# Two-slot buffering of the natural-layout context in storage shared with the combine-weight rows, with earlier context loads

A Trainium2 kernel in raw Bass, reviewed for correctness before it was run.

## The reference

~~~python
import numpy as np
import jax
import jax.numpy as jnp
def _softmax(x, axis=-1):
    return jax.nn.softmax(x, axis=axis)
def _gelu(x):
    return jax.nn.gelu(x, approximate=True)
def _silu(x):
    return jax.nn.silu(x)
def _sigmoid(x):
    return jax.nn.sigmoid(x)
def _layernorm(x, axis=-1, eps=1e-05):
    m = jnp.mean(x, axis=axis, keepdims=True)
    v = jnp.var(x, axis=axis, keepdims=True)
    return (x - m) / jnp.sqrt(v + eps)
def _scatter_add(tgt, idx, src, axis=0):
    return tgt.at[idx].add(src)
def _segment_sum(src, seg, n):
    return jax.ops.segment_sum(src, seg, n)
kernel_name = 'mk_xattn_ffn_d1_seqx_r4_c1189e'
def setup_inputs(seed: int=0):
    np.random.seed(seed)
    _w = jnp.asarray
    def _rec_inputs():
        import jax
        import jax.numpy as jnp
        _rk = jax.random.key(seed)
        x = -0.0003929 + 0.9999 * jax.random.normal(jax.random.fold_in(_rk, 1), (16, 112, 256), jnp.float32)
        _lenS = 112 - jax.random.randint(jax.random.fold_in(_rk, 7), (16,), 0, max(1, 112 // 4) + 1, jnp.int32)
        _lenS2 = 375 - jax.random.randint(jax.random.fold_in(_rk, 8), (16,), 0, max(1, 375 // 4) + 1, jnp.int32)
        _ctx_1024P = jax.random.normal(jax.random.fold_in(_rk, 11), (16, 16, 256), jnp.float32)
        _ctx_1024c = jax.random.dirichlet(jax.random.fold_in(_rk, 511), 0.3 * jnp.ones((16,), jnp.float32), (16, 375))
        _ctx_1024t = jnp.einsum('bsk,bkd->bsd', _ctx_1024c, _ctx_1024P)
        _ctx_1024t = _ctx_1024t * jax.lax.rsqrt(jnp.mean(jnp.square(_ctx_1024t)) + 1e-12) * 0.953939
        ctx_1024 = 2.81802e-05 + 1.00001 * (_ctx_1024t + 0.3 * jax.random.normal(jax.random.fold_in(_rk, 611), (16, 375, 256), jnp.float32))
        return (x, ctx_1024)
    x, ctx_1024 = _rec_inputs()
    def _L0_xattn_setup():
        import jax, jax.numpy as jnp
        import numpy as np
        DIM = 256
        B, TQ, TK = (8, 512, 512)
        key = jax.random.key(seed)
        ks = jax.random.split(key, 8)
        s = 1.0 / np.sqrt(DIM)
        return {'texto': jax.random.normal(ks[0], (B, TQ, DIM), dtype=jnp.float32), 'imagen': jax.random.normal(ks[1], (B, TK, DIM), dtype=jnp.float32), 'Wq': jax.random.normal(ks[2], (DIM, DIM), dtype=jnp.float32) * s, 'bq': jnp.zeros((DIM,), dtype=jnp.float32), 'Wk': jax.random.normal(ks[3], (DIM, DIM), dtype=jnp.float32) * s, 'bk': jnp.zeros((DIM,), dtype=jnp.float32), 'Wv': jax.random.normal(ks[4], (DIM, DIM), dtype=jnp.float32) * s, 'bv': jnp.zeros((DIM,), dtype=jnp.float32)}
    _L0_xattn_all = _L0_xattn_setup()
    _L0_xattn_in = {k: v for k, v in _L0_xattn_all.items() if k in ('Wq', 'bq', 'Wk', 'bk', 'Wv', 'bv')}
    del _L0_xattn_all
    def _L0_ffn_setup():
        import jax, jax.numpy as jnp
        import numpy as np
        B, S, H = (2, 256, 256)
        E, F = (8, 1024)
        GATE_TEMP = 0.1
        key = jax.random.key(seed)
        ks = jax.random.split(key, 6)
        s_h = 1.0 / np.sqrt(H)
        s_f = 1.0 / np.sqrt(F)
        return {'hidden_states': jax.random.normal(ks[0], (B, S, H), dtype=jnp.float32), 'w_router': jax.random.normal(ks[1], (H, E), dtype=jnp.float32) * s_h, 'w_gating': jax.random.normal(ks[2], (H, E), dtype=jnp.float32) * s_h, 'w_gate': jax.random.normal(ks[3], (E, H, F), dtype=jnp.float32) * s_h, 'w_up': jax.random.normal(ks[4], (E, H, F), dtype=jnp.float32) * s_h, 'w_down': jax.random.normal(ks[5], (E, F, H), dtype=jnp.float32) * s_f}
    _L0_ffn_all = _L0_ffn_setup()
    _L0_ffn_in = {k: v for k, v in _L0_ffn_all.items() if k in ('w_router', 'w_gating', 'w_gate', 'w_up', 'w_down')}
    del _L0_ffn_all
    return {'x': x, 'ctx_1024': ctx_1024, 'L0_xattn_Wq': _L0_xattn_in['Wq'], 'L0_xattn_bq': _L0_xattn_in['bq'], 'L0_xattn_Wk': _L0_xattn_in['Wk'], 'L0_xattn_bk': _L0_xattn_in['bk'], 'L0_xattn_Wv': _L0_xattn_in['Wv'], 'L0_xattn_bv': _L0_xattn_in['bv'], 'L0_ffn_w_router': _L0_ffn_in['w_router'], 'L0_ffn_w_gating': _L0_ffn_in['w_gating'], 'L0_ffn_w_gate': _L0_ffn_in['w_gate'], 'L0_ffn_w_up': _L0_ffn_in['w_up'], 'L0_ffn_w_down': _L0_ffn_in['w_down']}
def reference(x, ctx_1024, L0_xattn_Wq, L0_xattn_bq, L0_xattn_Wk, L0_xattn_bk, L0_xattn_Wv, L0_xattn_bv, L0_ffn_w_router, L0_ffn_w_gating, L0_ffn_w_gate, L0_ffn_w_up, L0_ffn_w_down):
    import jax
    import jax.numpy as jnp
    def _L0_xattn_ref(texto, imagen, Wq, bq, Wk, bk, Wv, bv):
        import jax, jax.numpy as jnp
        import numpy as np
        DIM = 256
        B, TQ, TK = (8, 512, 512)
        q = texto @ Wq + bq
        k = imagen @ Wk + bk
        v = imagen @ Wv + bv
        scale = 1.0 / jnp.sqrt(jnp.asarray(texto.shape[-1], dtype=q.dtype))
        scores = jnp.einsum('bqd,bkd->bqk', q, k) * scale
        attn = jax.nn.softmax(scores, axis=-1)
        return jnp.einsum('bqk,bkd->bqd', attn, v)
    def _L0_ffn_ref(hidden_states, w_router, w_gating, w_gate, w_up, w_down):
        import jax, jax.numpy as jnp
        import numpy as np
        B, S, H = (2, 256, 256)
        E, F = (8, 1024)
        GATE_TEMP = 0.1
        x = hidden_states
        router_probs = jax.nn.softmax(jnp.einsum('bsh,he->bse', x, w_router), axis=-1)
        gate_weights = jax.nn.softmax(jnp.einsum('bsh,he->bse', x, w_gating) / GATE_TEMP, axis=-1)
        g = jnp.einsum('bsh,ehf->ebsf', x, w_gate)
        u = jnp.einsum('bsh,ehf->ebsf', x, w_up)
        h = jax.nn.silu(g) * u
        expert_out = jnp.einsum('ebsf,efh->ebsh', h, w_down)
        cw = router_probs * gate_weights
        cw = cw / (jnp.sum(cw, axis=-1, keepdims=True) + 1e-09)
        out = jnp.einsum('ebsh,bse->bsh', expert_out, cw)
        return out
    x = x + _L0_xattn_ref(_layernorm(x, axis=-1), ctx_1024, L0_xattn_Wq, L0_xattn_bq, L0_xattn_Wk, L0_xattn_bk, L0_xattn_Wv, L0_xattn_bv)
    x = x + _L0_ffn_ref(_layernorm(x, axis=-1), L0_ffn_w_router, L0_ffn_w_gating, L0_ffn_w_gate, L0_ffn_w_up, L0_ffn_w_down)
    return x
_drawn_inputs = setup_inputs
def setup_inputs(seed=0):
    import zlib
    import numpy as np
    out = dict(_drawn_inputs(seed))
    spreads = {'L0_xattn_bq': (0.0, 0.312), 'L0_xattn_bk': (0.0, 0.8), 'L0_xattn_bv': (0.0, 0.1)}
    factors = {}
    for name, (base, spread) in spreads.items():
        noise = np.random.default_rng([zlib.crc32(name.encode()), seed]).standard_normal(out[name].shape)
        drawn = base * np.exp(spread * noise) if base else spread * noise
        out[name] = jnp.asarray(drawn.astype(out[name].dtype))
    for name, factor in factors.items():
        out[name] = (out[name] * factor).astype(out[name].dtype)
    return out
~~~

## The kernel before

This version passed the check below.

Parts that the change does not touch are left out, as marked.

~~~python
import concourse.bass as bass
from concourse import mybir
from contextlib import ExitStack
def xattn_ffn_kernel(nc, x, ctx, wq, bq, wk, bk, wv, bv, w_router, w_gating, w_gate, w_up, w_down, out):
    fp32, fp32r = mybir.dt.float32, mybir.dt.float32r
    ALU, ACT, AX = mybir.AluOpType, mybir.ActivationFunctionType, mybir.AxisListType
    B, TQ, D = x.shape
    TK = ctx.shape[1]
    E, _, F = w_gate.shape
    P = 128
    DK = D // P
    KT = 3
    KP = TK // KT
    SK = TK + TK % 2
    PAIRS = B // 2
    TP = 2 * TQ
    T = B * TQ
    CH = 4
    TC = T // CH
    BC = B // CH
    HALVES = 2
    FH = F // HALVES
    FT = FH // P
    STEPS = HALVES * CH * FT
    LAG = 2
    HS = 4
    EARLY = 2 * FT
    SCALE = float(D) ** -0.5
    EPS = 1e-5
    TEMP = 0.1
    DMA = 16
    x_v = x.rearrange("b q d -> q b d")
    out_v = out.rearrange("b q d -> q b d")
    ctx_v = ctx.rearrange("(n two) (p t) d -> n p two (t d)", two=2, t=KT)
    gate_v = w_gate.rearrange("e (k p) (h f) -> e h p k f", p=P, h=HALVES)
    up_v = w_up.rearrange("e (k p) (h f) -> e h p k f", p=P, h=HALVES)
    down_v = w_down.rearrange("e (h t p) d -> e h p t d", p=P, h=HALVES)
    cw_dram = nc.dram_tensor("cw_dram", (E, T), fp32).ap()
    es = ExitStack()
    with es:
        def sb(name, shape, dt=fp32):
            return es.enter_context(nc.sbuf_tensor(name, shape, dt))
        def sem(name):
            return es.enter_context(nc.semaphore(name))
        def at_least(engine, semaphore, count):
            if not isinstance(count, int) or count > 0:
                engine.wait_ge(semaphore, count)
        ident = sb("ident", [P, P])
        ones = sb("ones", [P, TQ])
        eps_c = sb("eps_c", [TQ, B])
        power_c = sb("power_c", [TQ, B])
        zero_c = sb("zero_c", [TQ, B])
        b_raw = sb("b_raw", [P, 2, DK])
        b_split = sb("b_split", [P, 2, DK, 2], fp32r)
        bqk_prod = sb("bqk_prod", [P, DK])
        qbias = sb("qbias", [P, DK])
        vb_sum = sb("vb_sum", [P, DK])
        v_row = sb("v_row", [TQ, D])
        bk_cols = sb("bk_cols", [P, DK, 2, TQ], fp32r)
        c0 = sb("c0", [TQ, 1])
        m_hi = sb("m_hi", [P, DK, D], fp32r)
        m_lo = sb("m_lo", [P, DK, D], fp32r)
        wv_hi = sb("wv_hi", [P, DK, D], fp32r)
        wv_lo = sb("wv_lo", [P, DK, D], fp32r)
        wr_raw = sb("wr_raw", [P, DK, 2 * E])
        wr_hi = sb("wr_hi", [P, DK, 2 * E], fp32r)
        wr_lo = sb("wr_lo", [P, DK, 2 * E], fp32r)
        xs = sb("xs", [TQ, B, D])
        h_in_hi = sb("h_in_hi", [P, DK, T], fp32r)
        h_in_lo = sb("h_in_lo", [P, DK, T], fp32r)
        w_raw = sb("w_raw", [P, 3, DK * FH])
        w_hi = sb("w_hi", [P, HALVES, 3, DK * FH], fp32r)
        w_lo = sb("w_lo", [P, HALVES, 3, DK * FH], fp32r)
        cn_hi, cn_lo = [w[0:KP, HALVES - 1, :, :].rearrange("p a n -> p (a n)")[:, 0:4 * KT * D]
                        .rearrange("p (s b t d) -> p s b t d", s=2, b=2, t=KT) for w in (w_hi, w_lo)]
        ct_hi = sb("ct_hi", [P, 2, DK, SK], fp32r)
        ct_lo = sb("ct_lo", [P, 2, DK, SK], fp32r)
        ctx_nat = sb("ctx_nat", [KP, 2, KT * D])
        xt_hi = sb("xt_hi", [P, DK, TP], fp32r)
        xt_lo = sb("xt_lo", [P, DK, TP], fp32r)
        q_hi = sb("q_hi", [P, DK, TP], fp32r)
        q_lo = sb("q_lo", [P, DK, TP], fp32r)
        at_hi = sb("at_hi", [P, DK, TP], fp32r)
        at_lo = sb("at_lo", [P, DK, TP], fp32r)
        pt_hi = sb("pt_hi", [KP, 2, KT, TQ], fp32r)
        pt_lo = sb("pt_lo", [KP, 2, KT, TQ], fp32r)
        st_hi = sb("st_hi", [P, DK, TP], fp32r)
        st_lo = sb("st_lo", [P, DK, TP], fp32r)
        bn1 = sb("bn1", [TQ, B, 6])
        mv1 = sb("mv1", [TQ, B, 2])
        bn2 = sb("bn2", [TQ, 2, 6])
        mv2 = sb("mv2", [TQ, 2, 2])
        var1, rstd1, shift1, bias1 = (sb(n, [TQ, B]) for n in ("var1", "rstd1", "shift1", "bias1"))
        var2, rstd2, shift2, bias2 = (sb(n, [TQ, 2]) for n in ("var2", "rstd2", "shift2", "bias2"))
        q_bk = sb("q_bk", [TQ, 2])
        top = sb("top", [TQ, 2])
        top_all = sb("top_all", [TQ, 2])
        neg_top = sb("neg_top", [TQ, 2])
        mass = sb("mass", [TQ, 2])
        inv_mass = sb("inv_mass", [TQ, 2])
        logits = sb("logits", [TQ, B, 2 * E])
        lg = sb("lg", [TQ, B * 2, E])
        lg_f = lg[:, :, :].rearrange("p b e -> p (b e)")
        lg_top = sb("lg_top", [TQ, B * 2])
        lg_sum = sb("lg_sum", [TQ, B * 2])
        cw = sb("cw", [TQ, B, E])
        cw_sum = sb("cw_sum", [TQ, B])
        cw_t = sb("cw_t", [TQ, E, B])
        cw_rows = sb("cw_rows", [P, TQ])
        cw_all = sb("cw_all", [P, T])
        acc = sb("acc", [P, DK, T])
        acc_f = acc[:, :, :].rearrange("p k t -> p (k t)")
        ctx_raw = acc_f[0:KP, 0:2 * KT * D].rearrange("p (b n) -> p b n", b=2)
        at0 = 2 * KT * D
        xn = acc_f[0:TQ, at0:at0 + 2 * D].rearrange("p (b n) -> p b n", b=2)
        at0 += 2 * D
        probs = acc_f[0:TQ, at0:at0 + 2 * TK].rearrange("p (b n) -> p b n", b=2)
        at0 += 2 * TK
        mix = acc_f[0:TQ, at0:at0 + 2 * D].rearrange("p (b n) -> p b n", b=2)
        part = sb("part", [P, 2, DK, TC])
        part_f = part[:, :, :, :].rearrange("p s k t -> p (s k t)")
        q_prod = part_f[0:TQ, 5 * D:7 * D].rearrange("p (b n) -> p b n", b=2)
        xn2 = part_f[0:TQ, 0:2 * D].rearrange("p (b n) -> p b n", b=2)
        bv_all = part_f[0:TQ, 2 * D:3 * D]
        hs = sb("hs", [P, 2, HS, TC], fp32r)
        hs_f = hs[:, :, :, :].rearrange("p a s t -> p (a s t)")
        wt = [hs_f[:, i * DK * D:(i + 1) * DK * D].rearrange("p (k n) -> p k n", k=DK) for i in range(4)]
        wqt_hi, wqt_lo, wkt_hi, wkt_lo = wt
        act = sb("act", [P, 2, TC])
        hid = sb("hid", [P, 2, TC])
        wqk_raw = [w.rearrange("p s t -> p (s t)")[:, 0:DK * D].rearrange("p (k n) -> p k n", k=DK) for w in (act[:, :, :], hid[:, :, :])]
        wv_raw = part_f[:, 3 * D:(3 + DK) * D].rearrange("p (k n) -> p k n", k=DK)
        ps = es.enter_context(nc.psum_tensor("ps", [P, 8, 512], fp32))
        ps_x = ps[:, 0, 0:DK * TP].rearrange("p (k t) -> p k t", k=DK)
        ps_c = ps[:, 1:3, 0:TK]
        ps_s = [ps[0:TQ, 3 + b, 0:SK] for b in range(2)]
        ps_p = [ps[0:KP, 5 + b, 0:KT * TQ].rearrange("p (t q) -> p t q", t=KT) for b in range(2)]
        ps_a = ps[0:TQ, 6, :].rearrange("p (b n) -> p b n", b=2)
        ps_at = ps[:, 6, 0:DK * TP].rearrange("p (k t) -> p k t", k=DK)
        ps_o = ps[0:TQ, 6, :].rearrange("p (b n) -> p b n", b=2)
        ps_x2 = ps[:, 7, 0:DK * TP].rearrange("p (k t) -> p k t", k=DK)
        ps_l = ps[0:TQ, 7, DK * TP:DK * TP + 4 * E].rearrange("p (b n) -> p b n", b=2)
        ps_wt = [ps[:, 5 + i, :].rearrange("p (k n) -> p k n", k=DK) for i in range(2)]
        ps_idle = ps[0:TQ, 7, 0:2 * E * B]
        ps_m = ps[:, 3, :].rearrange("p (k n) -> p k n", k=DK)
        ps_v = ps[0:TQ, 4, 0:D]
        ps_b = ps[:, 4, D:D + 2 * DK].rearrange("p (a two) -> p a two", two=2)
        ps_c0 = ps[0:TQ, 4, D + 2 * DK:D + 2 * DK + 1]
        ps_g = [ps[:, i, 0:TC] for i in range(2)]
        ps_u = [ps[:, 2 + i, 0:TC] for i in range(2)]
        ps_d = [ps[:, 4 + 2 * i:6 + 2 * i, 0:TC] for i in range(2)]
        ps_cw = ps[:, 0, 0:TQ]
        ps_y = [ps[0:TQ, 4 + 2 * i:6 + 2 * i, :] for i in range(2)]
        x_parts = [sem(f"x_part{i}") for i in range(4)]
        weights_in, biases_in, router_in = [sem("wq_in"), sem("wk_in")], sem("biases_in"), sem("router_in")
        wv_in, bv_in = sem("wv_in"), sem("bv_in")
        zeros_set, consts_set, lg_cleared = sem("zeros_set"), sem("consts_set"), sem("lg_cleared")
        wt_ready, wt_hi_done, wt_lo_done = sem("wt_ready"), sem("wt_hi_done"), sem("wt_lo_done")
        m_ready, m_hi_done, m_lo_done = sem("m_ready"), sem("m_hi_done"), sem("m_lo_done")
        b_hi_done, b_split_done, vb_ready, vb_summed, vb_done, q_bk_done = (
            sem(n) for n in ("b_hi_done", "b_split_done", "vb_ready", "vb_summed", "vb_done", "q_bk_done"))
        wv_hi_done, wv_lo_done = sem("wv_hi_done"), sem("wv_lo_done")
# ... lines 163 to 169 left out
        stats1_done, xn_done = sem("stats1_done"), sem("xn_done")
        stats2_done, xn2_done = sem("stats2_done"), sem("xn2_done")
        top_done, top_all_done, neg_top_done, mass_inverted = sem("top_done"), sem("top_all_done"), sem("neg_top_done"), sem("mass_inverted")
        x1_done, logits_done = sem("x1_done"), sem("logits_done")
        norm_step, bias1_done, bias2_done = sem("norm_step"), sem("bias1_done"), sem("bias2_done")
        bv_added, cn_hi_done, cn_lo_done = sem("bv_added"), sem("cn_hi_done"), sem("cn_lo_done")
        ctx_in, nat_in, h_in_done = sem("ctx_in"), sem("nat_in"), sem("h_in_done")
        cw_step, lg_exp, cw_ready, cw_rows_ready, cw_rows_done, cw_stored = (
            sem(n) for n in ("cw_step", "lg_exp", "cw_ready", "cw_rows_ready", "cw_rows_done", "cw_stored"))
        cw_in = [sem(f"cw_in{c}") for c in range(CH)]
        w_in, w_hi_begun, w_hi_done, w_done = sem("w_in"), sem("w_hi_begun"), sem("w_hi_done"), sem("w_done")
        gate_ready, up_ready, down_ready = sem("gate_ready"), sem("up_ready"), sem("down_ready")
        act_done, hid_done, hid_hi_done, hid_lo_done = sem("act_done"), sem("hid_done"), sem("hid_hi_done"), sem("hid_lo_done")
        part_done, acc_done = sem("part_done"), sem("acc_done")
        y_ready, y_done, stored = sem("y_ready"), sem("y_done"), sem("stored")
        def inside(p):
            return not isinstance(p, int) or 0 <= p < PAIRS
        def three(w_high, w_low, m_high, m_low):
            return [(w_high, m_high), (w_high, m_low), (w_low, m_high)]
        def accumulate(dst, passes, first=True, last=True):
            for i, (w, m) in enumerate(passes):
                ins = nc.tensor.matmul(dst, w, m, start=first and i == 0, stop=last and i == len(passes) - 1)
            return ins
        def low(dst, src, high):
            return nc.vector.tensor_tensor(dst, src, high.bitcast(fp32), ALU.subtract)
        def half_weights(parts, half):
            gate = parts[:, half, 0, :].rearrange("p (k f) -> p k f", k=DK)
            up = parts[:, half, 1, :].rearrange("p (k f) -> p k f", k=DK)
            down = parts[:, half, 2, :].rearrange("p (t d) -> p t d", t=FT)
            return gate, up, down
        pieces = [(i, slice(j * 512, (j + 1) * 512)) for i in range(3) for j in range(DK * FH // 512)]
        block = es.enter_context(nc.Block())
        @block.sync
        def _(sp):
            for i, src in enumerate((wq, wk)):
                sp.dma_start(wqk_raw[i], src.rearrange("(k p) n -> p k n", p=P)).then_inc(weights_in[i], DMA)
            sp.dma_start(xs[:, 0:2, :], x_v[:, 0:2, :]).then_inc(x_parts[0], DMA)
            with nc.allow_non_contiguous_dma("a few short rows"):
                for i, src in enumerate((bq, bk)):
                    sp.dma_start(b_raw[:, i, :], src.rearrange("(k p) -> p k", p=P)).then_inc(biases_in, DMA)
            sp.dma_start(ctx_raw, ctx_v[0]).then_inc(ctx_in, DMA)
            sp.dma_start(xs[:, 2:4, :], x_v[:, 2:4, :]).then_inc(x_parts[1], DMA)
            sp.dma_start(bv_all, bv[None, :].broadcast_to((TQ, D))).then_inc(bv_in, DMA)
            sp.dma_start(wv_raw, wv.rearrange("(k p) n -> p k n", p=P)).then_inc(wv_in, DMA)
            with nc.allow_non_contiguous_dma("a few short rows"):
                for i, src in enumerate((w_router, w_gating)):
                    sp.dma_start(wr_raw[:, :, i * E:(i + 1) * E], src.rearrange("(k p) n -> p k n", p=P)).then_inc(router_in, DMA)
            sp.dma_start(xs[:, 4:8, :], x_v[:, 4:8, :]).then_inc(x_parts[2], DMA)
            def load_ctx(p):
                sp.wait_ge(ct_ready, 2 * p)
                sp.dma_start(ctx_raw, ctx_v[p]).then_inc(ctx_in, DMA)
            def load_nat(p):
                sp.wait_ge(cn_lo_done, 2 * p)
                sp.dma_start(ctx_nat[:], ctx_v[p]).then_inc(nat_in, DMA)
            def keep_input(p):
                sp.wait_ge(st_hi_done, p + 1)
                sp.wait_ge(st_lo_done, p + 1)
                sp.dma_start(h_in_hi[:, :, bass.ds(p * TP, TP)].bitcast(fp32), st_hi[:, :, :].bitcast(fp32)).then_inc(h_in_done, DMA)
                sp.dma_start(h_in_lo[:, :, bass.ds(p * TP, TP)].bitcast(fp32), st_lo[:, :, :].bitcast(fp32)).then_inc(h_in_done, DMA)
            def load_weights(e, half):
                at_least(sp, w_done, 2 * e + half)
                for i, v in enumerate((gate_v, up_v)):
                    sp.dma_start(w_raw[:, i, :].rearrange("p (k f) -> p k f", k=DK), v[e, half]).then_inc(w_in, DMA)
                sp.dma_start(w_raw[:, 2, :].rearrange("p (t d) -> p t d", t=FT), down_v[e, half]).then_inc(w_in, DMA)
            def load_cw(e, c):
                sp.dma_start(cw_all[:, c * TC:(c + 1) * TC],
                             cw_dram[e, c * TC:(c + 1) * TC][None, :].broadcast_to((P, TC))).then_inc(cw_in[c], DMA)
            sp.dma_start(ctx_nat[:], ctx_v[0]).then_inc(nat_in, DMA)
            sp.dma_start(xs[:, 8:B, :], x_v[:, 8:B, :]).then_inc(x_parts[3], DMA)
            load_ctx(1)
            load_weights(0, 0)
            load_ctx(2)
            load_nat(1)
            load_ctx(3)
            load_nat(2)
            with sp.Fori(2, PAIRS - 2) as p:
                load_ctx(p + 2)
                load_nat(p + 1)
                keep_input(p - 2)
            load_nat(PAIRS - 1)
            load_weights(0, 1)
            for p in range(PAIRS - 4, PAIRS):
                keep_input(p)
            sp.wait_ge(cw_rows_done, 1)
            sp.dma_start(cw_dram.rearrange("e (b t) -> (e b) t", t=TQ), cw_rows[:, :]).then_inc(cw_stored, DMA)
            sp.wait_ge(cw_stored, DMA)
            for c in range(CH):
                load_cw(0, c)
            with sp.Fori(0, E - 1) as e:
                load_weights(e + 1, 0)
                load_weights(e + 1, 1)
                for c in range(CH):
                    sp.wait_ge(part_done, 2 * CH * e + CH + c + 1)
                    load_cw(e + 1, c)
            for c in range(CH):
                sp.wait_ge(y_done, c + 1)
                sp.dma_start(out_v[:, c * BC:(c + 1) * BC, :], xs[:, c * BC:(c + 1) * BC, :]).then_inc(stored, DMA)
            sp.wait_ge(stored, DMA * CH)
        @block.gpsimd
        def _(pool):
            nc.gpsimd.memset(ident[:], 0.0).then_inc(zeros_set, 1)
            nc.gpsimd.memset(eps_c[:], EPS)
            nc.gpsimd.memset(power_c[:], -0.5)
            nc.gpsimd.memset(zero_c[:], 0.0)
            nc.gpsimd.memset(ones[:], 1.0)
            if SK > TK:
                for t in (ct_hi, ct_lo):
                    nc.gpsimd.memset(t[:, :, :, TK:SK].bitcast(fp32), 0.0)
            pool.wait_ge(zeros_set, 1)
            nc.gpsimd.affine_select(out=ident[:], in_=ident[:], compare_op=ALU.not_equal, fill=1.0, base=0,
                                    pattern=[[-1, P]], channel_multiplier=1).then_inc(consts_set, 1)
            pool.wait_ge(consts_set, 1)
            def norm_terms(mv, var, root, shift, bias, n, steps, done):
                nc.gpsimd.tensor_tensor(var, mv[:, :, 1], eps_c[:, 0:n], ALU.add).then_inc(norm_step, 1)
                pool.wait_ge(norm_step, steps + 1)
                nc.gpsimd.tensor_tensor(root, var, power_c[:, 0:n], ALU.pow).then_inc(norm_step, 1)
                pool.wait_ge(norm_step, steps + 2)
                nc.gpsimd.tensor_tensor(shift, mv[:, :, 0], root, ALU.mult).then_inc(norm_step, 1)
                pool.wait_ge(norm_step, steps + 3)
                nc.gpsimd.tensor_tensor(bias, zero_c[:, 0:n], shift, ALU.subtract).then_inc(done, 1)
            def norm2_terms(p, steps):
                pool.wait_ge(stats2_done, p + 1)
                norm_terms(mv2[:], var2[:], rstd2[:], shift2[:], bias2[:], 2, steps, bias2_done)
            def low_ctx(p):
                for b in range(2):
                    pool.wait_ge(cn_hi_done, 2 * p + b + 1)
                    nc.gpsimd.tensor_tensor(cn_lo[:, bass.ds(p % 2, 1), b, :, :], ctx_nat[:, b, :].rearrange("p (s t d) -> p s t d", s=1, t=KT),
                                            cn_hi[:, bass.ds(p % 2, 1), b, :, :].bitcast(fp32), ALU.subtract).then_inc(cn_lo_done, 1)
            def add_bv(p):
                pool.wait_ge(xn_done, p + 1)
                for b in range(2):
                    rows = xs[:, bass.ds(2 * p + b, 1), :]
                    ins = nc.gpsimd.tensor_tensor(rows, rows, bv_all[:, None, :], ALU.add)
                ins.then_inc(bv_added, 1)
            def low_weights(e, half, some=pieces):
                n = 2 * e + half
                pool.wait_ge(w_hi_done if some[-1] == pieces[-1] else w_hi_begun, n + 1)
                for i, s in some:
                    ins = nc.gpsimd.tensor_tensor(w_lo[:, half, i, s], w_raw[:, i, s], w_hi[:, half, i, s].bitcast(fp32), ALU.subtract)
                if some[-1] == pieces[-1]:
                    ins.then_inc(w_done, 1)
            def pair(p):
                if inside(p - 2):
                    norm2_terms(p - 2, 3 * (p + 2))
                if inside(p + 1):
                    add_bv(p + 1)
                if inside(p):
                    low_ctx(p)
            def norm1_terms(i, rows, stats):
                pool.wait_ge(stats1_done, stats)
                norm_terms(mv1[:, rows], var1[:, rows], rstd1[:, rows], shift1[:, rows], bias1[:, rows],
                           rows.stop - rows.start, 3 * i, bias1_done)
            norm1_terms(0, slice(0, 2), 1)
            norm1_terms(1, slice(2, 4), 2)
            norm1_terms(2, slice(4, 8), 4)
            pool.wait_ge(bv_in, DMA)
            add_bv(0)
            pair(0)
            low_weights(0, 0, pieces[:3])
            pair(1)
            norm1_terms(3, slice(8, B), 6)
            norm2_terms(0, 12)
            low_weights(0, 0, pieces[3:])
            add_bv(3)
            low_ctx(2)
            with pool.Fori(3, PAIRS - 2) as p:
                pair(p)
            for p in range(PAIRS - 2, PAIRS + 2):
                pair(p)
            def add_part(k, c):
                pool.wait_ge(part_done, k + 1)
                at_least(pool, acc_done, k - 2 * CH + 1)
                a = acc[:, :, c * TC:(c + 1) * TC]
                nc.gpsimd.tensor_tensor(a, a, part[:, c % 2, :, :], ALU.add).then_inc(acc_done, 1)
            def expert(e, first=False, last=False):
                if not first:
                    add_part(2 * CH * e - 1, CH - 1)
                low_weights(e, 1)
                if not first:
# ... lines 349 to 356 left out
                expert(e)
            expert(E - 1, last=True)
        @block.scalar
        def _(sc):
            def norm1(p):
                for b in range(2):
                    i = bass.ds(2 * p + b, 1)
                    ins = nc.scalar.activation(xn[:, b, :], xs[:, i, :], ACT.Identity, bias=bias1[:, i], scale=rstd1[:, i])
                ins.then_inc(xn_done, 1)
            def norm2(p):
                sc.wait_ge(bias2_done, p + 1)
                for b in range(2):
                    ins = nc.scalar.activation(xn2[:, b, :], xs[:, bass.ds(2 * p + b, 1), :], ACT.Identity,
                                               bias=bias2[:, b:b + 1], scale=rstd2[:, b:b + 1])
                ins.then_inc(xn2_done, 1)
            def xt_high(p):
                sc.wait_ge(xt_ready, p + 1)
                nc.scalar.copy(xt_hi[:], ps_x).then_inc(xt_hi_done, 1)
            def ct_high(p, b):
                sc.wait_ge(ct_ready, 2 * p + b + 1)
                nc.scalar.copy(ct_hi[:, b, :, 0:TK], ps_c).then_inc(ct_hi_done, 1)
            def q_high(p):
                sc.wait_ge(q_ready, p + 1)
                for j in range(DK):
                    ins = nc.scalar.activation(q_hi[:, j, :], ps_x[:, j, :], ACT.Identity, bias=qbias[:, j:j + 1])
                ins.then_inc(q_hi_done, 1)
            def exponentials(p):
                sc.wait_ge(neg_top_done, p + 1)
                for b in range(2):
                    nc.scalar.activation(probs[:, b, :], ps_s[b][:, 0:TK], ACT.Exp, bias=neg_top[:, b:b + 1],
                                         accum_out=mass[:, b:b + 1]).then_inc(probs_done, 1)
            def pt_high(p, b):
                sc.wait_ge(pt_ready, 2 * p + b + 1)
                nc.scalar.copy(pt_hi[:, b, :, :], ps_p[b]).then_inc(pt_hi_done, 1)
            def normalise(p):
                sc.wait_ge(mix_ready, p + 1)
                sc.wait_ge(mass_inverted, p + 1)
                for b in range(2):
                    ins = nc.scalar.activation(mix[:, b, :], ps_a[:, b, :], ACT.Identity, scale=inv_mass[:, b:b + 1])
                ins.then_inc(mix_done, 1)
            def at_high(p):
                sc.wait_ge(at_ready, p + 1)
                nc.scalar.copy(at_hi[:], ps_at).then_inc(at_hi_done, 1)
            def st_high(p):
                sc.wait_ge(x2t_ready, p + 1)
                at_least(sc, h_in_done, 2 * DMA * p)
                nc.scalar.copy(st_hi[:], ps_x2).then_inc(st_hi_done, 1)
            def cn_high(p):
                sc.wait_ge(nat_in, DMA * (p + 1))
                at_least(sc, mix_ready, p - 1)
                for b in range(2):
                    nc.scalar.copy(cn_hi[:, bass.ds(p % 2, 1), b, :, :],
                                   ctx_nat[:, b, :].rearrange("p (s t d) -> p s t d", s=1, t=KT)).then_inc(cn_hi_done, 1)
            def high_weights(e, half, some=pieces):
                n = 2 * e + half
                sc.wait_ge(w_in, 3 * DMA * (n + 1))
                at_least(sc, down_ready, CH * (n - 1))
                for i, s in some:
                    ins = nc.scalar.copy(w_hi[:, half, i, s], w_raw[:, i, s])
                ins.then_inc(w_hi_done if some[-1] == pieces[-1] else w_hi_begun, 1)
            def activate(e, s):
                n = STEPS * e + s
                sc.wait_ge(gate_ready, n + 1)
                at_least(sc, hid_done, n - 1)
                nc.scalar.activation(act[:, s % 2, :], ps_g[s % 2], ACT.Silu).then_inc(act_done, 1)
                sc.wait_ge(hid_done, n + 1)
                nc.scalar.copy(hs[:, 0, s % HS, :], hid[:, s % 2, :]).then_inc(hid_hi_done, 1)
            for i, hi in enumerate((wqt_hi, wkt_hi)):
                sc.wait_ge(wt_ready, i + 1)
                nc.scalar.copy(hi, ps_wt[i]).then_inc(wt_hi_done, 1)
            sc.wait_ge(bias1_done, 1)
            norm1(0)
            sc.wait_ge(m_ready, 1)
            nc.scalar.mul(m_hi[:], ps_m, SCALE).then_inc(m_hi_done, 1)
            xt_high(0)
            ct_high(0, 0)
            sc.wait_ge(vb_done, 1)
            q_high(0)
            sc.wait_ge(bias1_done, 2)
            sc.wait_ge(q_bk_done, 1)
            norm1(1)
            ct_high(0, 1)
            sc.wait_ge(wv_in, DMA)
            nc.scalar.copy(wv_hi[:], wv_raw).then_inc(wv_hi_done, 1)
            sc.wait_ge(router_in, 2 * DMA)
            nc.scalar.copy(wr_hi[:], wr_raw[:]).then_inc(wv_hi_done, 1)
            def pair(p):
                if inside(p - 1):
                    pt_high(p - 1, 0)
                    pt_high(p - 1, 1)
                if inside(p + 1):
                    xt_high(p + 1)
                second = isinstance(p, int) and p == 1
                if inside(p) and not second:
                    cn_high(p)
                if inside(p + 1):
                    ct_high(p + 1, 0)
                if second:
                    cn_high(p)
                if inside(p - 2):
                    norm2(p - 2)
                if inside(p):
                    exponentials(p)
                if inside(p - 1):
                    normalise(p - 1)
# ... lines 462 to 481 left out
            pair(1)
            with sc.Fori(2, PAIRS - 2) as p:
                pair(p)
            for p in range(PAIRS - 2, PAIRS):
                pair(p)
            last_pair = PAIRS - 1
            pt_high(last_pair, 0)
            pt_high(last_pair, 1)
# ... lines 490 to 517 left out
        def _(ve):
# ... lines 519 to 565 left out
            def residual1(p):
                ve.wait_ge(o_ready, p + 1)
                ve.wait_ge(bv_added, p + 1)
                rows = xs[:, bass.ds(2 * p, 2), :]
                nc.vector.tensor_tensor(rows, rows, ps_o, ALU.add).then_inc(x1_done, 1)
            def stats2(p):
                nc.vector.drain()
                for b in range(2):
                    ins = nc.vector.bn_stats(bn2[:, b, :], xs[:, bass.ds(2 * p + b, 1), :])
                nc.vector.drain()
                for b in range(2):
                    ins = nc.vector.bn_aggr(mv2[:, b, :], bn2[:, b, :])
                ins.then_inc(stats2_done, 1)
            def keep_logits(p):
                ve.wait_ge(logits_ready, p + 1)
                nc.vector.tensor_copy(logits[:, bass.ds(2 * p, 2), :], ps_l).then_inc(logits_done, 1)
            def hidden(e, s):
                n = STEPS * e + s
                ve.wait_ge(act_done, n + 1)
                ve.wait_ge(up_ready, n + 1)
                at_least(ve, hid_hi_done, n - 1)
                nc.vector.tensor_tensor(hid[:, s % 2, :], act[:, s % 2, :], ps_u[s % 2], ALU.mult).then_inc(hid_done, 1)
                ve.wait_ge(hid_hi_done, n + 1)
# ... lines 589 to 658 left out
            pair(1)
            with ve.Fori(2, PAIRS - 2) as p:
                pair(p)
            for p in range(PAIRS - 2, PAIRS):
                pair(p)
            last_pair = PAIRS - 1
            invert_mass(last_pair)
            pt_low(last_pair, 0)
# ... lines 667 to 680 left out
            lv = logits[:, :, :].rearrange("p b (two e) -> p (b two) e", two=2)
            ve.wait_ge(logits_done, PAIRS)
            nc.vector.tensor_reduce(lg_top[:], lv, AX.X, ALU.max).then_inc(cw_step, 1)
            ve.wait_ge(cw_step, 1)
# ... lines 685 to 707 left out
            def expert(e, first=False, last=False):
                for s in range(EARLY if first else 0, STEPS + (LAG if last else 0)):
# ... lines 710 to 712 left out
                    if turn is not None:
# ... lines 714 to 718 left out
                        if not fresh:
                            at_least(ve, acc_done, k - 2 - CH + 1)
                        dst = acc[:, :, c * TC:(c + 1) * TC] if fresh else part[:, c % 2, :, :]
                        nc.vector.tensor_tensor(dst, ps_d[c % 2], cw_all[:, None, c * TC:(c + 1) * TC].broadcast_to((P, DK, TC)),
                                                ALU.mult).then_inc(part_done, 1)
                        if last and i == 2 * CH - 1:
# ... lines 725 to 740 left out
        def _(pe):
            def transpose_norm(p):
                pe.wait_ge(xn_done, p + 1)
                at_least(pe, q_lo_done, p)
                for b in range(2):
                    for k in range(DK):
                        ins = nc.tensor.transpose(ps_x[:, k, b * TQ:(b + 1) * TQ], xn[:, b, k * P:(k + 1) * P], ident[0:TQ, 0:TQ])
                ins.then_inc(xt_ready, 1)
            def transpose_ctx(p, b):
                pe.wait_ge(ctx_in, DMA * (p + 1))
                at_least(pe, ct_lo_done, 2 * p + b)
                for k in range(DK):
                    for t in range(KT):
                        at = t * D + k * P
                        ins = nc.tensor.transpose(ps_c[:, k, t * KP:(t + 1) * KP], ctx_raw[:, b, at:at + P], ident[0:KP, 0:KP])
                ins.then_inc(ct_ready, 1)
            def queries(p):
# ... lines 758 to 770 left out
            def transpose_probs(p, b):
                pe.wait_ge(probs_done, 2 * p + b + 1)
                if b == 1:
                    at_least(pe, x1_done, p)
                for t in range(KT):
                    ins = nc.tensor.transpose(ps_p[b][:, t, :], probs[:, b, t * KP:(t + 1) * KP], ident[0:TQ, 0:TQ])
                ins.then_inc(pt_ready, 1)
            def mix_ctx(p):
                pe.wait_ge(pt_lo_done, 2 * p + 2)
                pe.wait_ge(cn_lo_done, 2 * p + 2)
                for b in range(2):
                    ins = accumulate(ps_a[:, b, :], [x for t in range(KT) for x in
                                                     three(pt_hi[:, b, t, :], pt_lo[:, b, t, :], cn_hi[:, p % 2, b, t, :], cn_lo[:, p % 2, b, t, :])])
                ins.then_inc(mix_ready, 1)
            def transpose_mix(p):
# ... lines 786 to 797 left out
            def transpose_norm2(p):
                pe.wait_ge(xn2_done, p + 1)
                at_least(pe, logits_done, p)
                for b in range(2):
                    for k in range(DK):
# ... lines 803 to 842 left out
            def pair(p):
# ... lines 844 to 870 left out
                if not inside(p + 1):
                    pe.wait_ge(probs_done, 2 * PAIRS - 1)
                    gate_up(0, 1)
                if inside(p - 1):
# ... lines 875 to 879 left out
            def gate_up(e, s, first=False):
# ... lines 881 to 887 left out
                if first and half == 0 and f == 0:
                    pe.wait_ge(h_in_done, 2 * DMA * PAIRS // CH * (c + 1))
                if first and s == EARLY:
                    pe.wait_ge(cw_rows_done, 1)
                at_least(pe, act_done, n - 1)
                accumulate(ps_g[s % 2], [t for k in range(DK) for t in
                                         three(gate_hi[:, k, cols], gate_lo[:, k, cols], h_in_hi[:, k, toks], h_in_lo[:, k, toks])]
                           ).then_inc(gate_ready, 1)
                at_least(pe, hid_done, n - 1)
                accumulate(ps_u[s % 2], [t for k in range(DK) for t in
                                         three(up_hi[:, k, cols], up_lo[:, k, cols], h_in_hi[:, k, toks], h_in_lo[:, k, toks])]
                           ).then_inc(up_ready, 1)
            def down(e, i, last=False):
# ... lines 901 to 904 left out
                if f == 0:
                    at_least(pe, part_done, 2 * CH * e + i // FT - 1)
                    if last and half == HALVES - 1 and c >= 2:
                        pe.wait_ge(y_done, c - 1)
# ... lines 909 to 930 left out
            pair(1)
            with pe.Fori(2, PAIRS - 2) as p:
                pair(p)
            for p in range(PAIRS - 2, PAIRS):
                pair(p)
            last_pair = PAIRS - 1
            transpose_probs(last_pair, 0)
            gate_up(0, 2)
            transpose_probs(last_pair, 1)
            pe.wait_ge(probs_done, 2 * PAIRS)
            pe.wait_ge(pt_lo_done, 2 * PAIRS - 1)
            down(0, 0)
            mix_ctx(last_pair)
# ... lines 944 to 956 left out
            gate_up(0, 7)
            pe.wait_ge(logits_done, PAIRS)
            down(0, 4)
            pe.wait_ge(cw_ready, 1)
# ... lines 961 to 968 left out
_INS = ['x', 'ctx_1024', 'L0_xattn_Wq', 'L0_xattn_bq', 'L0_xattn_Wk', 'L0_xattn_bk', 'L0_xattn_Wv', 'L0_xattn_bv',
        'L0_ffn_w_router', 'L0_ffn_w_gating', 'L0_ffn_w_gate', 'L0_ffn_w_up', 'L0_ffn_w_down']
def kernel(**inputs):
# ... lines 972 to 977 left out
    for name in _INS:
        a = _np.ascontiguousarray(inputs[name])
        arrays[f"in_{name}"] = a
        args.append(nc.dram_tensor(f"in_{name}", a.shape, _mybir.dt.from_np(a.dtype), kind="ExternalInput").ap())
    shape = tuple(inputs['x'].shape)
    args.append(nc.dram_tensor("out_dram", shape, _mybir.dt.from_np(_np.dtype('float32')), kind="ExternalOutput").ap())
# ... lines 984 to 986 left out
~~~

## The change

The natural-layout context buffer `ctx_nat` gets two slots chosen by `p % 2`, so that the next pair's rows can load while the current pair is split into `cn_hi` and `cn_lo`. The space comes from `cw_all`, which is needed only after the attention phase: both become views of one tensor, `shared`. The sync queue issues each `load_nat` one pair earlier, and a load now waits only for the split of the pair that last used its slot.

~~~diff
--- before.py
+++ after.py
@@ -74,9 +74,10 @@
         cn_hi, cn_lo = [w[0:KP, HALVES - 1, :, :].rearrange("p a n -> p (a n)")[:, 0:4 * KT * D]
                         .rearrange("p (s b t d) -> p s b t d", s=2, b=2, t=KT) for w in (w_hi, w_lo)]
         ct_hi = sb("ct_hi", [P, 2, DK, SK], fp32r)
         ct_lo = sb("ct_lo", [P, 2, DK, SK], fp32r)
-        ctx_nat = sb("ctx_nat", [KP, 2, KT * D])
+        shared = sb("shared", [P, 4 * KT * D])
+        ctx_nat = shared[0:KP, :].rearrange("p (s b n) -> p s b n", s=2, b=2)
         xt_hi = sb("xt_hi", [P, DK, TP], fp32r)
         xt_lo = sb("xt_lo", [P, DK, TP], fp32r)
         q_hi = sb("q_hi", [P, DK, TP], fp32r)
         q_lo = sb("q_lo", [P, DK, TP], fp32r)
@@ -106,9 +107,9 @@
         cw = sb("cw", [TQ, B, E])
         cw_sum = sb("cw_sum", [TQ, B])
         cw_t = sb("cw_t", [TQ, E, B])
         cw_rows = sb("cw_rows", [P, TQ])
-        cw_all = sb("cw_all", [P, T])
+        cw_all = shared[:, 0:T]
         acc = sb("acc", [P, DK, T])
         acc_f = acc[:, :, :].rearrange("p k t -> p (k t)")
         ctx_raw = acc_f[0:KP, 0:2 * KT * D].rearrange("p (b n) -> p b n", b=2)
         at0 = 2 * KT * D
@@ -218,10 +219,10 @@
             def load_ctx(p):
                 sp.wait_ge(ct_ready, 2 * p)
                 sp.dma_start(ctx_raw, ctx_v[p]).then_inc(ctx_in, DMA)
             def load_nat(p):
-                sp.wait_ge(cn_lo_done, 2 * p)
-                sp.dma_start(ctx_nat[:], ctx_v[p]).then_inc(nat_in, DMA)
+                at_least(sp, cn_lo_done, 2 * (p - 1))
+                sp.dma_start(ctx_nat[:, bass.ds(p % 2, 1)], ctx_v[p].rearrange("p (s b) n -> p s b n", s=1)).then_inc(nat_in, DMA)
             def keep_input(p):
                 sp.wait_ge(st_hi_done, p + 1)
                 sp.wait_ge(st_lo_done, p + 1)
                 sp.dma_start(h_in_hi[:, :, bass.ds(p * TP, TP)].bitcast(fp32), st_hi[:, :, :].bitcast(fp32)).then_inc(h_in_done, DMA)
@@ -233,21 +234,21 @@
                 sp.dma_start(w_raw[:, 2, :].rearrange("p (t d) -> p t d", t=FT), down_v[e, half]).then_inc(w_in, DMA)
             def load_cw(e, c):
                 sp.dma_start(cw_all[:, c * TC:(c + 1) * TC],
                              cw_dram[e, c * TC:(c + 1) * TC][None, :].broadcast_to((P, TC))).then_inc(cw_in[c], DMA)
-            sp.dma_start(ctx_nat[:], ctx_v[0]).then_inc(nat_in, DMA)
+            load_nat(0)
             sp.dma_start(xs[:, 8:B, :], x_v[:, 8:B, :]).then_inc(x_parts[3], DMA)
             load_ctx(1)
+            load_nat(1)
             load_weights(0, 0)
             load_ctx(2)
-            load_nat(1)
+            load_nat(2)
             load_ctx(3)
-            load_nat(2)
+            load_nat(3)
             with sp.Fori(2, PAIRS - 2) as p:
                 load_ctx(p + 2)
-                load_nat(p + 1)
+                load_nat(p + 2)
                 keep_input(p - 2)
-            load_nat(PAIRS - 1)
             load_weights(0, 1)
             for p in range(PAIRS - 4, PAIRS):
                 keep_input(p)
             sp.wait_ge(cw_rows_done, 1)
@@ -292,9 +293,9 @@
                 norm_terms(mv2[:], var2[:], rstd2[:], shift2[:], bias2[:], 2, steps, bias2_done)
             def low_ctx(p):
                 for b in range(2):
                     pool.wait_ge(cn_hi_done, 2 * p + b + 1)
-                    nc.gpsimd.tensor_tensor(cn_lo[:, bass.ds(p % 2, 1), b, :, :], ctx_nat[:, b, :].rearrange("p (s t d) -> p s t d", s=1, t=KT),
+                    nc.gpsimd.tensor_tensor(cn_lo[:, bass.ds(p % 2, 1), b, :, :], ctx_nat[:, bass.ds(p % 2, 1), b, :].rearrange("p s (t d) -> p s t d", t=KT),
                                             cn_hi[:, bass.ds(p % 2, 1), b, :, :].bitcast(fp32), ALU.subtract).then_inc(cn_lo_done, 1)
             def add_bv(p):
                 pool.wait_ge(xn_done, p + 1)
                 for b in range(2):
@@ -405,9 +406,9 @@
                 sc.wait_ge(nat_in, DMA * (p + 1))
                 at_least(sc, mix_ready, p - 1)
                 for b in range(2):
                     nc.scalar.copy(cn_hi[:, bass.ds(p % 2, 1), b, :, :],
-                                   ctx_nat[:, b, :].rearrange("p (s t d) -> p s t d", s=1, t=KT)).then_inc(cn_hi_done, 1)
+                                   ctx_nat[:, bass.ds(p % 2, 1), b, :].rearrange("p s (t d) -> p s t d", t=KT)).then_inc(cn_hi_done, 1)
             def high_weights(e, half, some=pieces):
                 n = 2 * e + half
                 sc.wait_ge(w_in, 3 * DMA * (n + 1))
                 at_least(sc, down_ready, CH * (n - 1))
~~~

## The check

The check is the build for the chip, then a run in the instruction-level simulator with its race detector on. The run must end, and the outputs must be finite and agree with the reference within bounds. The ways it can end:

A. it passes
B. a data race: two accesses to the same memory (SBUF, PSUM or DRAM) that nothing orders, a PSUM bank conflict among them
C. a semaphore race: a wait that different increments can meet, or an increment or clear that is not ordered with a wait and can change what the wait sees
D. deadlock or hang: instructions wait on each other for ever, whether the build finds the cycle, the simulator stops, or the run times out
E. NaN or inf turns up in an output or on the way
F. wrong values: finite, but they differ from the reference by more than the check allows
G. a read of memory that was never written or still holds another tile's data, or an access out of bounds
H. the build refuses the kernel: no space, an operand or instruction that the hardware rules do not allow, or a check of the builder such as low-precision accumulation
I. the chip stops the program with an error

## The review, before the run

**Space and views.** Before, `ctx_nat` took 1536 floats per partition and `cw_all` 1792, 3328 in all. `shared` takes 4·3·256 = 3072, so the footprint shrinks. `cw_all = shared[:, 0:T]` uses 1792 of them. It is now an access pattern, but `bv_all[:, None, :]` already indexes one with `None`.

**Shapes.** `ctx_v[p]` is [125, 2, 768] and becomes [125, 1, 2, 768], which matches `ctx_nat[:, bass.ds(p % 2, 1)]`. The readers' [125, 1, 3, 256] views match `cn_hi` and `cn_lo`. Run-time `p % 2` slices were already used on `cn_lo`, and `keep_input` already issues a DMA to a run-time SBUF offset. Build risk is small.

**Reuse of a slot.** `load_nat(p)` overwrites the data of pair p-2. It waits on `at_least(sp, cn_lo_done, 2 * (p - 1))`, which means both `low_ctx(p-2)` subtractions are complete. Each of those waited on `cn_hi_done`, so the ScalarE reads are complete too. This is safe.

**`cw_all` over `ctx_nat`.** `load_cw(0, c)` follows `cw_rows_done` and `cw_stored`. Those depend on the logits of all pairs, hence on `mix_ctx(7)`, which waits `cn_lo_done` 16. The last readers of `ctx_nat` are done, so this is safe.

**Deadlock.** Every sync wait stays or gets weaker at its place in the stream. `load_nat(2)` needs `cn_lo_done` 2, `load_nat(3)` needs 4, and loop trips 2 to 5 need 6, 8, 10 and 12. The prologue issues loads 0 to 3 and the loop issues 4 to 7, so there are eight loads and `nat_in` ends at 128, which is what `cn_high(7)` needs. No cycle was found.

**Weights over `cn_hi`/`cn_lo`.** The dropped wait of 14 before `load_weights(0, 1)` guarded `ctx_nat`; `w_raw` is guarded by `w_done`. The ScalarE writes into the second half of `w_hi` are unchanged in program order, although part of that order is in lines not shown.

**Counting on `nat_in`: least trust.** `cn_high(p)` waits `sc.wait_ge(nat_in, DMA * (p + 1))`. In the old code `load_nat(p)` waited `cn_lo_done >= 2 * p`, so load p was issued only after load p-1 had landed and been consumed. At most one load was in flight, and each threshold had one possible meaning.

Now `load_nat(0)` and `load_nat(1)` carry no `cn_lo_done` wait. Only `load_ctx(1)`'s `ct_ready >= 2` stands between them. That count comes from the PE transposes of `ctx_raw`, which depend on `ctx_in` and the `ct_hi`/`ct_lo` copies, never on `nat_in`.

Both loads can therefore be in flight on one semaphore when ScalarE waits for 16. Part of load 0's increments plus part of load 1's can make 16 while slot 0 is incomplete. Later, `cn_high(1)` waits for 32, but load 2 needs only `cn_lo_done` 2, so loads 0 and 2 could make 32 without load 1. The pattern holds for every adjacent pair.

Sharing one issuing queue does not help. The Trainium skill's page "DMA: Bandwidth & Descriptors" says completion is not in order per issuing engine, and asks for one semaphore per in-flight slot.

The rest of the kernel follows that rule. `x_parts`, `weights_in` and `cw_in` have one semaphore per concurrent load. `biases_in`, `router_in` and each `w_in` group are waited on only as a full batch. `ctx_in` is serialised by `ct_ready`. Only `nat_in` now breaks it. A race detector that follows ordering should reject the `nat_in` wait, even if simulated DMA timing would give correct numbers. Two semaphores selected by slot parity would close it.

**Numerics.** The arithmetic is unchanged.

A 13%, B 9%, C 70%, D 2%, E 1%, F 1%, G 1%, H 3%, I 0%.

Forecast: C

## The result

The version failed with a semaphore race.

~~~text
SemaphoreRace: Activation (I-618) waits for semaphore $168 nat_in >= 16, which can be met by SP (I-64) (incremented it to 16) and also by SP (I-68) (incremented it to 32): on hardware the wait may pass after either.
~~~

## The repair

A later version passed the same check. Against the failing version:

~~~diff
--- before.py
+++ after.py
@@ -214,18 +214,19 @@
             sp.dma_start(wv_raw, wv.rearrange("(k p) n -> p k n", p=P)).then_inc(wv_in, DMA)
             with nc.allow_non_contiguous_dma("a few short rows"):
                 for i, src in enumerate((w_router, w_gating)):
                     sp.dma_start(wr_raw[:, :, i * E:(i + 1) * E], src.rearrange("(k p) n -> p k n", p=P)).then_inc(router_in, DMA)
             sp.dma_start(xs[:, 4:8, :], x_v[:, 4:8, :]).then_inc(x_parts[2], DMA)
             def load_ctx(p):
                 sp.wait_ge(ct_ready, 2 * p)
                 sp.dma_start(ctx_raw, ctx_v[p]).then_inc(ctx_in, DMA)
             def load_nat(p):
+                at_least(sp, nat_in, DMA * p)
                 at_least(sp, cn_lo_done, 2 * (p - 1))
                 sp.dma_start(ctx_nat[:, bass.ds(p % 2, 1)], ctx_v[p].rearrange("p (s b) n -> p s b n", s=1)).then_inc(nat_in, DMA)
             def keep_input(p):
                 sp.wait_ge(st_hi_done, p + 1)
                 sp.wait_ge(st_lo_done, p + 1)
                 sp.dma_start(h_in_hi[:, :, bass.ds(p * TP, TP)].bitcast(fp32), st_hi[:, :, :].bitcast(fp32)).then_inc(h_in_done, DMA)
                 sp.dma_start(h_in_lo[:, :, bass.ds(p * TP, TP)].bitcast(fp32), st_lo[:, :, :].bitcast(fp32)).then_inc(h_in_done, DMA)
             def load_weights(e, half):
                 at_least(sp, w_done, 2 * e + half)
~~~

## Why

The change broke the rule that let `nat_in` be counted in multiples of 16.

**Before.** `load_nat(p)` waited `sp.wait_ge(cn_lo_done, 2 * p)`. That count means both subtractions of `low_ctx(p-1)` are complete. They follow `cn_high(p-1)`, which had waited `nat_in` for `DMA * p`. So load p was issued only after load p-1 had landed, and only one load was ever outstanding on `nat_in`.

**After.** The wait is `at_least(sp, cn_lo_done, 2 * (p - 1))`. This is the right bound for reuse of a two-slot buffer, since slot `p % 2` was last used by pair p-2. It says nothing about load p-1.

For p = 0 and p = 1 the count is not positive, so `at_least` emits no wait at all. Between the two DMAs the sync queue issues the last `xs` load and `load_ctx(1)`. The only wait there is `ct_ready` reaching 2. The PE transposes raise `ct_ready` from `ctx_raw`, after waits on `ctx_in` and `ct_lo_done`, and neither is tied to `nat_in`.

**The message.** Only `load_nat` increments `nat_in`, so the first increment in sync order (to 16) is load 0 and the second (to 32) is load 1. These are SP I-64 and I-68. The spacing also fits: the DMA of load 0, the `xs` DMA, the `ct_ready` wait, the `ctx_raw` DMA, the DMA of load 1.

A ScalarE wait on `nat_in` for 16 is `DMA * (p + 1)` with p = 0, so I-618 is the wait in `cn_high(0)`. Nothing orders load 1's increment after load 0's completion or after that wait, so either increment can meet it. If load 1 helps to meet it, `cn_high(0)` may copy slot 0 before load 0 is complete.

The later trips have the same form. Load 2 needs `cn_lo_done` 2, which shows that the wait for 16 has passed but not that load 1 has landed. The wait of `cn_high(1)` for 32 could then be met with load 2's help. The tool reported only the first case.

**The repair.** One line is added to `load_nat`: `at_least(sp, nat_in, DMA * p)`. When the sync queue reaches load p, loads 0 to p-1 have added at most 16p, so this wait passes only when all of them have landed. Load p+1 cannot be issued before `nat_in` reaches 16(p+1), so only load p can complete the threshold of `cn_high(p)`.

This cures the ordering and does not merely silence the check. At most one natural-layout load is in flight again. Two slots still loosen the order: load p no longer waits for pair p-1 to be split into `cn_hi` and `cn_lo`. The price is that the sync queue stops until the previous load has landed.

The `cn_lo_done` wait stays in the repaired version and is still needed to protect the slot. The `shared` tensor, the `cw_all` view, the slot indexing in `low_ctx` and `cn_high`, and the earlier positions of the loads are identical in the passing version. None of them is wrong in itself, though the earlier positions let load 1 be issued ahead of `load_ctx(2)` and its wait for `ct_ready` 4.

**Not settled.** No run shows the failing version's outputs, so whether simulated timing would have given correct numbers is unknown. One semaphore per slot is another possible cure, not run.

## On a chip

It can do harm: the Trainium skill's page "DMA: Bandwidth & Descriptors" records stale reads on trn2 when two DMAs in flight share one semaphore. By its rule for HWDGE, a 125-partition copy would use 5 engines if its slowest dim is carried as 125, so 11 of the 16 counts arrive at once, and two such loads show 22 before any data need have landed. Whether load 0 would in fact still be in flight when load 1 is issued depends on timing that nothing shown measures.

## The review in hindsight

The review forecast C and named the wait that the tool then reported. The deciding step was to ask what each threshold on `nat_in` had rested on in the old code: "At most one load was in flight, and each threshold had one possible meaning." It then saw that loads 0 and 1 carry no `cn_lo_done` wait, and traced the one wait between them, `ct_ready`, back to sources that never touch `nat_in`.

It also kept the two questions apart: reuse of the slot is safe under `2 * (p - 1)`, while the count is not.

One weakness lies in the suggested cure, "Two semaphores selected by slot parity would close it." Loads 4 to 7 are issued inside `sp.Fori`, where `p` is a run-time value, and nothing shown selects a semaphore by such a value. That cure would probably need the loop unrolled by two, with new thresholds. The repair that passed is a single wait on `nat_in` itself.

## What to carry to other kernels

When a buffer goes from one slot to two and its reuse wait is relaxed by one trip, check what else the old wait was ordering. It may have been the only thing that kept one DMA at a time on the completion semaphore. For each threshold on such a semaphore, ask whether a DMA beyond those it counts may be issued before the counted ones have all landed; if so, the wait is ambiguous. Making the issuer wait for the earlier load's full count, as here, or giving each in-flight slot its own semaphore are cures to consider; recount the thresholds after either.
